# A change to a kernel

A Trainium2 kernel in raw Bass. Each change is traced through the code before it is run; then its result is given, and at the end why.

## The inputs

The reference program's inputs, by name, type and shape:

~~~text
x: float32 [16, 256, 256]
ctx_768: float32 [16, 77, 192]
mask_BxS2_bk0: bool [16, 77]
mask_BxS_bf1: bool [16, 256]
mask_BxS2_bf1: bool [16, 77]
L0_attn_W: float32 [256, 256]
L0_xattn_W_q: float32 [256, 512]
L0_xattn_W_k: float32 [192, 512]
L0_xattn_W_v: float32 [192, 512]
L0_xattn_W_o: float32 [512, 256]
L0_xattn_b_o: float32 [256]
L0_ffn_router_w: float32 [256, 8]
L0_ffn_router_b: float32 [8]
L0_ffn_W1: float32 [8, 256, 1024]
L0_ffn_b1: float32 [8, 1024]
L0_ffn_W2: float32 [8, 1024, 256]
L0_ffn_b2: float32 [8, 256]
L1_attn_ln1_g: float32 [256]
L1_attn_ln1_b: float32 [256]
L1_attn_ln2_g: float32 [256]
L1_attn_ln2_b: float32 [256]
L1_attn_time_mix_k: float32 [256]
L1_attn_time_mix_v: float32 [256]
L1_attn_time_mix_r: float32 [256]
L1_attn_time_decay: float32 [256]
L1_attn_time_first: float32 [256]
L1_attn_Wk: float32 [256, 256]
L1_attn_Wv: float32 [256, 256]
L1_attn_Wr: float32 [256, 256]
L1_attn_Wo: float32 [256, 256]
L1_attn_cmix_k: float32 [256]
L1_attn_cmix_r: float32 [256]
L1_attn_Wck: float32 [1024, 256]
L1_attn_Wcv: float32 [256, 1024]
L1_attn_Wcr: float32 [256, 256]
L1_xattn_Wq: float32 [256, 128]
L1_xattn_Wk: float32 [192, 128]
L1_xattn_Wv: float32 [192, 256]
L1_xattn_W_film_in: float32 [256, 512]
L1_xattn_b_film_in: float32 [512]
L1_xattn_W_film_out: float32 [256, 512]
L1_xattn_b_film_out: float32 [512]
L1_xattn_g_norm_in: float32 [256]
L1_xattn_b_norm_in: float32 [256]
L1_xattn_g_norm_out: float32 [256]
L1_xattn_b_norm_out: float32 [256]
L1_xattn_g_ffn: float32 [256]
L1_xattn_b_ffn: float32 [256]
L1_xattn_W1: float32 [256, 1024]
L1_xattn_b1: float32 [1024]
L1_xattn_W2: float32 [1024, 256]
L1_xattn_b2: float32 [256]
L1_xattn_log_dt: float32 [256]
L1_xattn_A_re: float32 [256, 64]
L1_xattn_A_im: float32 [256, 64]
L1_xattn_C_re: float32 [256, 64]
L1_xattn_C_im: float32 [256, 64]
L1_xattn_D_skip: float32 [256]
L1_xattn_mod_gate: float32 []
L1_ffn_weights: float32 [256, 256]
L1_ffn_scale: float32 [256]
L1_ffn_bias: float32 [256]
~~~

## The kernel

This version passes the check below. Parts that the changes do not touch are left out, as marked.

~~~python
from contextlib import ExitStack
import numpy as np
import concourse.bass as bass
from concourse import mybir
F32 = mybir.dt.float32
I32 = mybir.dt.int32
U32 = mybir.dt.uint32
U8 = mybir.dt.uint8
ALU = mybir.AluOpType
ACT = mybir.ActivationFunctionType
AX = mybir.AxisListType
P = 128
B, S, D = 16, 256, 256
KD = D // P
# ... lines 15 to 51 left out
        last = nc.vector.bn_stats(st[:, t, :], x)
# ... lines 53 to 56 left out
        last = nc.vector.bn_aggr(mv[:, t, :], st[:, t, :])
# ... lines 58 to 66 left out
def past(engine, sem, i):
    if i >= 0:
        engine.wait_ge(sem, i + 1)
def attention_and_router(nc, args, X, k, hot, xs_dram, chunks, cxT, cxU, sent, scattered):
    WINDOW, KEYS = 64, 192
    J, C, H, DH, E = 77, 192, 8, 64, 8
# ... lines 73 to 81 left out
        Wq, Wo, bo = sb("Wq", [P, KD, INNER]), sb("Wo", [P, MB, D]), sb("bo", [P, D])
        Wk, Wv = sb("Wk", [P, 2, INNER]), sb("Wv", [P, 2, INNER])
        mask, bias = sb("mask", [P, B * J], U8), sb("bias", [P, B, J])
        rw, rb, number = sb("rw", [P, KD, E]), sb("rb", [P, E]), sb("number", [P, E])
# ... lines 86 to 119 left out
        def x_of(i):
            return X[:, 2 * i:2 * i + 2, :]
# ... lines 122 to 173 left out
            def rstd(s, mv, var, out, i):
                pool.wait_ge(s["aggr"], i + 1)
                nc.gpsimd.tensor_scalar(var[:], mv[:, :, 1], EPS, None, ALU.add).then_inc(s["var"], 1)
                pool.wait_ge(s["var"], i + 1)
                nc.gpsimd.tensor_tensor(out[:], var[:], k["minus_half"][:], ALU.pow).then_inc(s["rstd"], 1)
# ... lines 179 to 222 left out
            def apply(s, mv, rs, x, h, i):
                dve.wait_ge(s["rstd"], i + 1)
                for t in range(2):
                    last = ve.tensor_scalar(h[:, t, :], x[:, t, :], mv[:, t, 0:1], rs[:, t:t + 1],
                                            ALU.subtract, ALU.mult)
                last.then_inc(s["h"], 1)
# ... lines 229 to 397 left out
            def turned(s, h, i):
                act.wait_ge(s["hTp"], i + 1)
                ac.activation(h[0], h[1], ACT.Copy).then_inc(s["hT"], 1)
            def queries(i, half):
                act.wait_ge(b[("q01", "q23")[half]], i + 1)
                ac.activation(qTB[:, 2 * half:2 * half + 2, :], p_qa[:, half, :].rearrange("p (m q) -> p m q", m=2),
                              ACT.Copy, scale=float(DH) ** -0.5).then_inc(b[("qT01", "qT23")[half]], 1)
# ... lines 405 to 494 left out
            def turn(out, h):
                for t in range(2):
                    for kb in range(KD):
                        last = te.transpose(out[:, kb, t * P:(t + 1) * P], h[:, t, kb * P:(kb + 1) * P], k["ident"][:])
                return last
# ... lines 500 to 703 left out
        tot, row = sb("tot", [P, E]), sb("row", [P, NT, E])
# ... lines 705 to 757 left out
    FB = F // P
# ... lines 759 to 764 left out
        xs, b1, b2 = sb("xs", [P, XB, D]), sb("b1", [P, 2, FB]), sb("b2", [P, 2, D])
        st, mv = sb("st", [P, 6]), sb("mv", [P, 2])
        var, rstd = sb("var", [P, 1]), sb("rstd", [P, 1])
        h, hT = sb("h", [P, D]), sb("hT", [P, 2, KD, P])
        W1, uT = sb("W1", [P, WB, KD, F]), sb("uT", [P, 2, FB, P])
# ... lines 770 to 777 left out
        gate = sb("gate", [P, 1])
# ... lines 779 to 790 left out
        row = spare[0:1, 3840:4864]
        WvT, folded = (other[:, 512 * o:512 * (o + 1)].rearrange("p (k d) -> p k d", k=2) for o in range(2))
        g_in, b_in = other[:, 1024:1280], other[:, 1280:1536]
        fwd = spare[:, 0:256]
        KT = spare[:, 1024:1536].rearrange("p (k d) -> p k d", k=KD)
        skip = spare[0:1, 1536:1792]
        spec = spare[:, 3840:4864].rearrange("p (f d) -> p f d", f=4)
# ... lines 798 to 931 left out
                ve.tensor_copy(hT[:, i % 2], p_hT[:, 0:D].rearrange("p (k q) -> p k q", k=KD)).then_inc(s["hT"], 1)
# ... lines 933 to 935 left out
                ve.tensor_tensor(xs[:, i % XB, :], xs[:, i % XB, :], b2[:, i % 2, :], ALU.add).then_inc(s["xb"], 1)
            def output(i):
                dve.wait_ge(s["yp"], i + 1)
                dve.wait_ge(s["xb"], i + 1)
                if i >= 2:
                    dve.wait_ge(dma[f"stored{i % 2}"], 16 * (i // 2))
                ve.tensor_tensor(y[:, i % 2, :], p_y[:, 0:D], xs[:, i % XB, :], ALU.add).then_inc(s["y"], 1)
# ... lines 943 to 958 left out
                ve.tensor_tensor(row[:, 0:D], row[:, 0:D], g_in[0:1, :], ALU.mult).then_inc(c["row"], 1)
# ... lines 960 to 1020 left out
            def square():
                product(t4[:, 0:2, :, :, 15:16], base.unsqueeze(4), base, 1)
                step(ve.tensor_copy(base.unsqueeze(4), t4[:, 0:2, :, :, 15:16]))
# ... lines 1024 to 1053 left out
                ve.tensor_tensor(spec[:, 3], p_k2[:, 1, D:2 * D], spec[:, 0], ALU.subtract).then_inc(c["spec"], 1)
# ... lines 1055 to 1154 left out
                    last = nc.tensor.transpose(p_hT[:, kb * P:(kb + 1) * P], h[:, kb * P:(kb + 1) * P], k["ident"][:])
# ... lines 1156 to 1225 left out
def latest(engine, *users):
    for sem, i in users:
        if 0 <= i < B:
            engine.wait_ge(sem, i + 1)
            return
def mixing_and_state_space(nc, args, k, place, ys_dram, cxT, cxU, out, ahead, lw, folded_film, folded_row, spectrum_in):
# ... lines 1232 to 1238 stand in the diff
    ROWS = ("L1_xattn_g_norm_out", "L1_xattn_b_norm_out", "L1_xattn_b2", "L1_ffn_bias")
    with ExitStack() as ctx:
        def sb(name, shape, dt=F32):
            return ctx.enter_context(nc.sbuf_tensor("E_" + name, shape, dt))
        def ps(name, shape):
            return ctx.enter_context(nc.psum_tensor("E_" + name, shape, F32))
        w = {"sign": sb("sign", [P, KD, D]), "scale": sb("scale", [P, D]), "Wvf": sb("Wvf", [P, 2, 4 * D]),
             "VW": sb("VW", [J + 1, 4 * D])}
        fourier = {"fwd": sb("fwd", [P, 2 * P]), "spec": sb("spec", [P, 4, D])}
        inv, Wq, Wk = sb("inv", [P, 2, P]), sb("Wq", [P, KD, P]), sb("Wk", [P, 2, P])
        W1, W2 = sb("W1", [P, KD, DM]), sb("W2", [P, FB, D])
# ... lines 1250 to 1254 left out
        rowb = {n: sb(n, [P, D]) for n in ROWS}
        col = {n: ahead[n] for n in COLUMNS}
        gf, bf, b1 = ahead["gf"], ahead["bf"], ahead["b1"]
# ... lines 1258 to 1267 left out
        L1, L2, LE, L3, L4, L6 = (norm(n) for n in ("1", "2", "E", "3", "4", "6"))
        v2D, rsD, v2E, rsE = (sb(n, [P, 2]) for n in ("v2D", "rs2D", "v2E", "rs2E"))
        hD, n1D, x1 = sb("hD", [P, 2, 2, D]), sb("n1D", [P, 2, D]), sb("x1", [P, 2, D])
        mix, mixB = sb("mix", [P, 3, KD, S]), sb("mixB", [P, 2, 3, KD, S])
        cmix, cmixB = sb("cmix", [P, 2, KD, S]), sb("cmixB", [P, 2, 2, KD, S])
        diff, ex4 = sb("diff", [P, KD, S]), sb("ex4", [P, 4, KD, S])
        val, gate = sb("val", [P, KD, S]), sb("gate_", [P, KD, S])
        aa, bb, pp = (sb(n, [P, KD, S]) for n in ("aa", "bb", "pp"))
        num = sb("num", [P, KD, S])
        nv = diff
        hid, gate2 = sb("hid", [P, FB, S]), sb("gate2", [P, 2, D])
        hE, u = sb("hE", [P, 2, 2, D]), sb("u", [P, 2, D])
        xT, qkT, kTz, heads = sb("xT", [P, KD, S]), sb("qkT", [P, S + J]), sb("kTz", [P, H, J]), sb("heads", [P, H, J])
        sc, wk, ex = sb("sc", [P, 2, H, J]), sb("wk", [P, 2, H, J]), sb("ex", [P, 2, H, J])
        m8 = sb("m8", [P, 4, 2, H, 8])
        nmx, sm, rs = sb("nmx", [P, 2, H]), sb("sm", [P, 2, H]), sb("rs", [P, 2, H])
        am, amT = sb("am", [P, 2, J]), sb("amT", [J + 1, S])
        fo, tB = sb("fo", [P, 2, D]), sb("tB", [P, 4, D])
        tA, tC, tD = sb("tA", [P, 4, D]), u[:], x1[:]
        n3, xb = sb("n3", [P, 2, D]), sb("xb", [P, 2, D])
        ob = tB[:, 0:2]
        p_T, p_Y = ps("pT", [P, 2, 256]), ps("pY", [P, 2, 256])
        p_K, p_U, p_S = ps("pK", [P, 4, 256]), ps("pU", [P, 4, 256]), ps("pS", [P, 2, 512])
        row = {n: rowb[n][:].unsqueeze(1).to_broadcast([P, 2, D]) for n in ROWS}
        d = semaphores(nc, ctx, "D", "init cols ag1 rs1 rsD h n1 T1 mA mB mix kp vp rp diff val gate r4 r123 ppn ex "
                       "num den inv rw state op x1 ag2 rs2 n2 xx1")
# ... lines 1294 to 1301 left out
        def x_of(t):
            a = 2 * (t % RING)
# ... lines 1304 to 1309 stand in the diff
            return p_U[:].rearrange("p q d -> p (q d)").rearrange("p (a f) -> p a f", a=2) if b % 2 else p_S[:]
        @block.sync
        def _(sp):
            def load(to, n, sem):
# ... lines 1314 to 1348 left out
            sp.dma_start(W2[:], args["L1_xattn_W2"].rearrange("(k p) o -> p k o", p=P)).then_inc(cw["wide"], 16)
            load_context(2)
# ... lines 1351 to 1357 stand in the diff
        @block.gpsimd
        def _(pool):
            g = nc.gpsimd
            steps = 0
            def chained(instruction):
                nonlocal steps
                steps += 1
                instruction.then_inc(step["pool"], 1)
# ... lines 1366 to 1402 left out
            def state(t):
# ... lines 1404 to 1413 left out
                g.tensor_tensor(aa[:], aa[:], ex4[:, 3], ALU.add).then_inc(d["state"], 1)
            def add_norm_bias(i):
                pool.wait_ge(e["h"], i + 1)
                pool.wait_ge(e["agE"], i + 1)
# ... lines 1418 to 1425 stand in the diff
                g.tensor_tensor(x_of(t), x_of(t), x1[:], ALU.add).then_inc(d["xx1"], 1)
# ... lines 1427 to 1442 left out
            for hd in range(H):
# ... lines 1444 to 1450 stand in the diff
                if n + 3 < B:
# ... lines 1452 to 1458 stand in the diff
                if t < B:
                    state(t)
# ... lines 1461 to 1466 left out
                if t < B:
                    rstd(d["ag2"], L2, d["rs2"], t, (d["n2"],))
# ... lines 1469 to 1474 stand in the diff
            steps = 0
            def chained(instruction):
                nonlocal steps
                steps += 1
                instruction.then_inc(step["dve"], 1)
# ... lines 1480 to 1516 left out
                v.tensor_tensor(mix[:], mix[:], mixB[:, (t + 1) % 2], ALU.add).then_inc(d["mix"], 1)
# ... lines 1518 to 1521 left out
                v.tensor_tensor(diff[:], pp[:], p_K[:, 0:2], ALU.subtract).then_inc(d["diff"], 1)
# ... lines 1523 to 1531 left out
                v.tensor_tensor(num[:], ex4[:, 0], aa[:], ALU.mult).then_inc(d["num"], 1)
# ... lines 1533 to 1557 left out
            def add_channel_mix(t):
                dve.wait_ge(z["cA"], t + 1)
                past(dve, z["cB"], t - 1)
                v.tensor_tensor(cmix[:], cmix[:], cmixB[:, (t + 1) % 2], ALU.add).then_inc(z["cmix"], 1)
# ... lines 1562 to 1570 left out
            def stats_E(j):
                dve.wait_ge(z["x"], j + 1)
                stats(LE, x_of(j), e["agE"])
            def keys(j):
                past(dve, e["sc"], j - 1)
                chained(v.tensor_scalar(vbias[:], vmask[:, j, :], 1.0, 1e30, ALU.subtract, ALU.mult))
                dve.wait_ge(e["qT"], j + 1)
                v.tensor_tensor(kTz[:], qkT[:, S:S + J].unsqueeze(1).to_broadcast([P, H, J]), heads[:],
                                ALU.mult).then_inc(e["kTz"], 1)
            def scores(j):
                dve.wait_ge(e["scp"], j + 1)
# ... lines 1582 to 1588 stand in the diff
            def take(j, turn):
                src = sc if turn == 0 else wk
# ... lines 1591 to 1603 left out
            def average(j):
# ... lines 1605 to 1626 left out
                last.then_inc(e["am"], 1)
            def film(j, t):
# ... lines 1629 to 1653 stand in the diff
                    settled()
                    v.tensor_tensor(tA[:, 0:4:2], tA[:, 0:4:2], tB[:, 1:4:2], ALU.subtract).then_inc(e["Y"], 1)
                    v.tensor_tensor(tA[:, 1:4:2], tA[:, 1:4:2], tB[:, 0:4:2], ALU.add).then_inc(e["Y"], 1)
# ... lines 1657 to 1678 stand in the diff
                for a in range(2):
                    dve.wait_ge(step["dve"], steps - 1 + a)
                    last = v.scalar_tensor_tensor(out=x_of(p)[:, a, :], in0=xb[:, a, :], scalar=L4["rs"][:, a:a + 1],
# ... lines 1682 to 1698 stand in the diff
                chained(v.tensor_scalar(sign, sign, 0.0, 2.0, ALU.is_ge, ALU.mult))
# ... lines 1700 to 1702 left out
                v.tensor_tensor(sign, sign, w["scale"][:].unsqueeze(1).to_broadcast([P, KD, D]),
                                ALU.mult).then_inc(f["sign"], 1)
            columns()
            stats_1(0)
            masks()
# ... lines 1708 to 1714 stand in the diff
                if n == 3:
# ... lines 1716 to 1760 left out
                if 0 <= p < B:
                    bounded(p)
                if 0 <= j < B:
# ... lines 1764 to 1769 stand in the diff
            steps = 0
            def chained(instruction):
                nonlocal steps
                steps += 1
                instruction.then_inc(step["act"], 1)
            def settled():
                act.wait_ge(step["act"], steps)
            def apply(L, x, y, sem):
                for a in range(2):
                    last = a_.activation(y[:, a, :], x[:, a, :], ACT.Identity, bias=L["nmr"][:, a:a + 1],
                                         scale=L["rs"][:, a:a + 1])
                last.then_inc(sem, 1)
            def again(h, y, r, sem):
                for a in range(2):
                    last = a_.activation(y[:, a, :], h[:, a, :], ACT.Copy, scale=r[:, a:a + 1])
                last.then_inc(sem, 1)
# ... lines 1786 to 1807 left out
            def channel_mixes_A(t):
                act.wait_ge(z["T2"], t + 1)
                affine(cmix, p_T, scaleA, biasA, 2, 3, z["cA"])
            def channel_mixes_B(t):
                past(act, z["cmix"], t - 1)
                affine(cmixB[:, t % 2], p_T, scaleB, biasB, 2, 3, z["cB"])
# ... lines 1814 to 1843 left out
            def gate_channel(t):
                act.wait_ge(z["rr"], t + 1)
                past(act, z["x"], t - 1)
                a_.activation(gate2[:], p_Y[:], ACT.Tanh, scale=0.5).then_inc(z["gate2"], 1)
            def rectify(t, half, q):
                act.wait_ge(z[f"kkp{half}{q}"], t + 1)
                a_.activation(hid[:, 4 * half + 2 * q:4 * half + 2 * q + 2, :], p_K[:, 2 * q:2 * q + 2, :],
                              ACT.Relu).then_inc(z[f"rl{half}{q}"], 1)
            def square(t, half):
                for q in range(2):
                    act.wait_ge(z[f"rl{half}{q}"], t + 1)
                part = hid[:, 4 * half:4 * half + 4, :]
# ... lines 1856 to 1872 stand in the diff
                a_.activation(qkT[:], p_T[:].rearrange("p a q -> p (a q)")[:, 0:S + J], ACT.Copy).then_inc(e["qT"], 1)
            def exps_E(j):
                act.wait_ge(e["nmx"], j + 1)
                past(act, e["am"], j - 1)
                for t in range(2):
                    for hd in range(H):
                        last = a_.activation(ex[:, t, hd, :], sc[:, t, hd, :], ACT.Exp, bias=nmx[:, t, hd:hd + 1])
                last.then_inc(e["ex"], 1)
            def keep_context(*batches):
                for b in batches:
# ... lines 1883 to 1886 left out
                    a_.activation(held[0:count, b % 2, :].rearrange("j (a f) -> j a f", a=2), context_bank(b)[0:count],
                                  ACT.Copy).then_inc(e["vc"], 1)
            def average(j):
# ... lines 1890 to 1921 stand in the diff
            n_1(0)
            act.wait_ge(d["cols"], 2)
            mixes_A(0)
# ... lines 1925 to 1931 stand in the diff
                if 0 <= c < B:
                    channel_mixes_A(c)
# ... lines 1934 to 1940 left out
                if 0 <= p < B:
                    h_6(p)
                if 0 <= c < B:
# ... lines 1944 to 1950 stand in the diff
                    n_1(t + 1)
# ... lines 1952 to 1980 left out
                    keep_context(6, 7)
# ... lines 1982 to 1988 stand in the diff
                    n_2(t)
                if 0 <= j < B:
                    film(j, 0)
                if 0 <= c < B:
                    queries(c)
                if t + 2 < B:
# ... lines 1995 to 2000 stand in the diff
            def turn(x, to=p_T):
                for a in range(2):
                    for kb in range(KD):
                        last = te.transpose(to[:, kb, a * P:(a + 1) * P], x[:, a, kb * P:(kb + 1) * P], k["ident"][:])
                return last
            def rows_times(x, W, to):
                for a in range(2):
                    for kb in range(KD):
                        last = te.matmul(to[:, a, :], x[:, kb, a * P:(a + 1) * P], W[:, kb, :],
                                         start=kb == 0, stop=kb == KD - 1)
                return last
# ... lines 2012 to 2038 left out
            def turn_2(n, c):
                pe.wait_ge(d["n2"], c + 1)
                latest(pe, (e["qT"], n - 2), (d["mB"], n))
# ... lines 2042 to 2050 stand in the diff
                    else:
                        latest(pe, (d[("ppn", "val")[bank]], n), (z[f"rl1{bank}"], n - 2))
                    for q in (2 * bank, 2 * bank + 1):
                        for kb in range(KD):
                            fb = 4 * half + q
                            last = te.matmul(p_K[:, q, :], Wck[:, kb, fb * P:(fb + 1) * P], cmix[:, 0, kb, :],
                                             start=kb == 0, stop=kb == KD - 1)
                    last.then_inc(z[f"kkp{half}{bank}"], 1)
            def channel_out(n, c, a, first, end):
                if a == 0:
                    pe.wait_ge(z["kk0"], c + 1)
                    pe.wait_ge(z["kk1"], c + 1)
                    latest(pe, (e["Yr"], n - 3), (z["gate2"], c))
                for fb in range(first, end):
                    last = te.matmul(p_Y[:, a, :], hid[:, fb, a * P:(a + 1) * P], Wcv[:, fb, :],
                                     start=fb == 0, stop=fb == FB - 1)
                if end == FB:
# ... lines 2068 to 2091 stand in the diff
                for b in tiles:
                    cols = context_rows(b)
                    to = context_bank(b)[0:cols.stop - cols.start]
# ... lines 2095 to 2098 left out
                    for q in range(2):
                        rows = slice(64 * q, 64 * q + 64)
                        last = te.matmul(to[:, q, :], cxU[rows, b % 2].rearrange("p i j -> p (i j)")[:, cols],
                                         w["Wvf"][rows, 1, q * 512:(q + 1) * 512], start=False, stop=True)
# ... lines 2103 to 2116 stand in the diff
                for q in range(2):
                    last = te.matmul(p_S[:, q, :], amT[:, t * P:(t + 1) * P], VW[j % 2][:, q * 512:(q + 1) * 512],
                                     start=True, stop=True)
# ... lines 2120 to 2142 stand in the diff
                    pe.wait_ge(e["n3T"], i + 1)
                    pe.wait_ge(e["tAB"], i + 1)
# ... lines 2145 to 2181 stand in the diff
                    pe.wait_ge(cw["wide"], 16)
                if n == 4:
                    pe.wait_ge(f["sign"], 1)
# ... lines 2185 to 2242 left out
                if 0 <= j < B:
                    film(j, 0)
                if 0 <= c < B:
# ... lines 2246 to 2251 stand in the diff
    FB = F // P
    with ExitStack() as ctx:
        def sb(name, shape, dt=F32):
            return ctx.enter_context(nc.sbuf_tensor(name, shape, dt))
        k = {"ident": sb("ident", [P, P]), "zero": sb("zero", [P, P]), "minus_half": sb("minus_half", [P, 2])}
# ... lines 2257 to 2259 left out
                 "b1": sb("b1", [P, 4 * D // P]), "tmask": sb("tmask", [P, NT], U8),
# ... lines 2261 to 2265 left out
        spectrum = nc.dram_tensor("spectrum", (P, 4, D), F32).ap()
        xs_dram = nc.dram_tensor("sorted_x", (E * B * S, D), F32).ap()
        ys_dram = nc.dram_tensor("sorted_y", (BLOCKS * P, D), F32).ap()
        with ExitStack() as early:
# ... lines 2270 to 2273 left out
            sent = {"ones": early.enter_context(nc.sbuf_tensor("C_ones", [P, P], F32)),
                    "seen": seen,
                    "rank": early.enter_context(nc.sbuf_tensor("C_rank", [P, NT], F32))}
# ... lines 2277 to 2308 left out
    forward = _np.concatenate([_np.cos(angle), _np.sin(angle)], axis=1)
# ... lines 2310 to 2316 left out
~~~

## The check

Each version is built for the chip and then run in the instruction-level simulator with its race detector on. The run must end, and the outputs must be finite and agree with the reference within bounds. A version can fail by a data race, a semaphore race, a deadlock, NaN or inf, wrong values, a read of memory that it has not written, or a refusal by the build. The simulator fills memory that was never written with NaN and refuses most reads of bytes that still belong to an earlier tile.

## Change 1, to the kernel above

~~~diff
--- before.py
+++ after.py
@@ -1232,7 +1232,6 @@
     J, C, H, DH, DM = 77, 192, 4, 32, 4 * D
     FB = DM // P
     RING = 8
-    LAST = B - 3
     ROWS_OF_PARITY = B // 2 * J
     TILES = 2 * -(-ROWS_OF_PARITY // P)
     TAKEN = float(np.float32(-3e38))
@@ -1304,6 +1303,41 @@
             return X[:, a:a + 2, :]
         def mixer_turn(t):
             return p_S[:, 0, :].rearrange("p (k q) -> p k q", k=KD) if t > 2 else p_T
+        E12, E13, E14, E15 = B - 4, B - 3, B - 2, B - 1
+        wide_S = p_S[:].rearrange("p a (q d) -> p (a q) d", q=2)
+        wide_K = p_K[:].rearrange("p q d -> p (q d)").rearrange("p (a f) -> p a f", a=2)
+        def u_of(j):
+            return mix[:, j - E14] if j >= E14 else u[:]
+        def fo_of(j):
+            return {E14: mix[:, 2], E15: mixB[:, 1, 1]}[j] if j >= E14 else fo[:]
+        def hE_of(j):
+            return mixB[:, 1, 0] if j == E15 else hE[:, j % 2]
+        def hET_of(j):
+            return num[:] if j == E15 else xT[:]
+        def xb_of(p):
+            return mixB[:, 0, p - E13] if p >= E13 else xb[:]
+        def ob_of(p):
+            return (aa, bb, pp, diff)[p - E12][:] if p >= E12 else ob
+        def h6_of(p):
+            return hD[:, p % 2] if p >= E12 else n3[:]
+        def h6T_of(p):
+            return (val, gate)[p % 2][:] if p >= E12 else xT[:]
+        def hid_of(i):
+            return ex4[:].rearrange("p a k q -> p (a k) q") if i in (E13, E15) else hid[:]
+        def scores_bank(j):
+            return wide_K if j == E15 else p_S
+        def average_bank(j):
+            return p_S[:, 0] if j >= E14 else p_T[:, 0, :]
+        def forward_bank(i):
+            return wide_S if i == E15 else p_U[:]
+        def inverse_bank(i):
+            return p_K[:, 0:2] if i >= E13 else p_Y[:]
+        def network_bank(i):
+            return p_U[:, 0:2] if i == E15 else p_Y[:]
+        def turn_6_bank(p):
+            return p_K[:, 2:4] if p >= E12 else p_T[:]
+        def project_bank(p):
+            return p_K[:, 2:4] if p >= E12 else p_U[:, 2:4]
         def context_rows(b):
             return slice(P * (b // 2), min(P * (b // 2) + P, ROWS_OF_PARITY))
         def context_bank(b):
@@ -1351,7 +1385,7 @@
             load_context(3)
             for p in range(B):
                 sp.wait_ge(f["ob"], p + 1)
-                sp.dma_start(out[p].rearrange("(s p) d -> p s d", p=P), ob).then_inc(f["out"], 16)
+                sp.dma_start(out[p].rearrange("(s p) d -> p s d", p=P), ob_of(p)).then_inc(f["out"], 16)
                 if p + 4 < B:
                     load_context(p + 4)
             sp.wait_ge(f["out"], 16 * B)
@@ -1418,8 +1452,11 @@
                 g.tensor_tensor(x_of(i), x_of(i), row["L1_xattn_b_norm_out"], ALU.add).then_inc(f["Xb"], 1)
             def add_b2(i):
                 pool.wait_ge(e["xt"], i + 1)
-                past(pool, f["x"], i - 1)
-                g.tensor_tensor(xb[:], fo[:], row["L1_xattn_b2"], ALU.add).then_inc(e["xb"], 1)
+                if i < E13:
+                    past(pool, f["x"], i - 1)
+                else:
+                    pool.wait_ge(d["mix"], B)
+                g.tensor_tensor(xb_of(i), fo_of(i), row["L1_xattn_b2"], ALU.add).then_inc(e["xb"], 1)
             def add_x1(t):
                 pool.wait_ge(d["x1"], t + 1)
                 pool.wait_ge(d["h"], t + 1)
@@ -1444,7 +1481,7 @@
                 g.memset(heads[DH * hd:DH * hd + DH, hd, :], 1.0).then_inc(d["init"], 1)
                 pool.wait_ge(d["init"], 7 + hd)
             first(1)
-            for n in range(B + 4):
+            for n in range(B):
                 t, c, i, p = n, n - 1, n - 3, n - 4
                 if 0 <= p < B:
                     rstd(f["ag4"], L4, f["rs4"], p, (f["x"],))
@@ -1452,7 +1489,7 @@
                     gather(n + 3)
                 if 0 <= p < B:
                     rstd(f["ag6"], L6, f["rs6"], p, (f["h6"],))
-                if 0 <= i < LAST:
+                if 0 <= i < E13:
                     spectrum(i)
                 if 0 <= i < B:
                     rstd(e["ag3"], L3, e["rs3"], i, (e["n3"],))
@@ -1469,6 +1506,29 @@
                     add_x1(t)
                 if t + 2 < B:
                     first(t + 2)
+            def rstd_4(p):
+                rstd(f["ag4"], L4, f["rs4"], p, (f["x"],))
+            def rstd_6(p):
+                rstd(f["ag6"], L6, f["rs6"], p, (f["h6"],))
+            def rstd_3(i):
+                rstd(e["ag3"], L3, e["rs3"], i, (e["n3"],))
+                add_b2(i)
+            rstd_4(E12)
+            add_norm_bias(E13)
+            add_norm_bias(E14)
+            rstd(e["agE"], LE, e["rsE"], E15, (e["h"],))
+            twice(LE, v2E, rsE, e["rsE2"], E15, (e["n1"],))
+            rstd_3(E13)
+            add_norm_bias(E15)
+            rstd_6(E12)
+            rstd_3(E14)
+            rstd_4(E13)
+            rstd_3(E15)
+            rstd_6(E13)
+            rstd_4(E14)
+            rstd_6(E14)
+            rstd_4(E15)
+            rstd_6(E15)
         @block.vector
         def _(dve):
             v = nc.vector
@@ -1582,7 +1642,7 @@
                 settled()
                 bias = vbias[:].unsqueeze(1).to_broadcast([P, H, J])
                 for t in range(2):
-                    last = v.scalar_tensor_tensor(out=sc[:, t], in0=p_S[:, t, 0:H * J].rearrange("p (h j) -> p h j", h=H),
+                    last = v.scalar_tensor_tensor(out=sc[:, t], in0=scores_bank(j)[:, t, 0:H * J].rearrange("p (h j) -> p h j", h=H),
                                                   scalar=float(DH) ** -0.5, in1=bias, op0=ALU.mult, op1=ALU.add)
                 last.then_inc(e["sc"], 1)
                 dve.wait_ge(e["sc"], j + 1)
@@ -1629,25 +1689,26 @@
                 if t == 0:
                     dve.wait_ge(e["n1"], j + 1)
                 dve.wait_ge(e[f"fp{t}"], j + 1)
-                chained(v.tensor_tensor(u[:, t, :], u[:, t, :], p_S[:, 0, 0:D], ALU.mult))
+                chained(v.tensor_tensor(u_of(j)[:, t, :], u_of(j)[:, t, :], p_S[:, 0, 0:D], ALU.mult))
                 settled()
-                v.tensor_tensor(u[:, t, :], u[:, t, :], p_S[:, 0, D:2 * D], ALU.add).then_inc(e["u"], 1)
+                v.tensor_tensor(u_of(j)[:, t, :], u_of(j)[:, t, :], p_S[:, 0, D:2 * D], ALU.add).then_inc(e["u"], 1)
                 dve.wait_ge(e[f"fo{t}"], j + 1)
-                v.tensor_tensor(hE[:, j % 2, t, :], hE[:, j % 2, t, :], p_S[:, 1, D:2 * D], ALU.add).then_inc(e["hs"], 1)
+                v.tensor_tensor(hE_of(j)[:, t, :], hE_of(j)[:, t, :], p_S[:, 1, D:2 * D], ALU.add).then_inc(e["hs"], 1)
             def spectrum(i):
                 dve.wait_ge(e["Up"], i + 1)
                 past(dve, e["yp"], i - 1)
                 if i >= 2:
-                    dve.wait_ge(f["out"], 16 * (i - 1))
+                    dve.wait_ge(f["out"], 16 * min(i - 1, E12))
                 past(dve, d["xx1"], min(i + 2, B - 1))
                 past(dve, d["n2"], min(i + 2, B - 1))
+                bank, tC = forward_bank(i), u_of(i)
                 for part, dst in ((0, tA[:]), (1, tB[:])):
-                    v.tensor_tensor(dst, p_U[:], fourier["spec"][:, part:part + 1, :].to_broadcast([P, 4, D]), ALU.mult)
+                    v.tensor_tensor(dst, bank, fourier["spec"][:, part:part + 1, :].to_broadcast([P, 4, D]), ALU.mult)
                 for part, dst in ((2, tC), (3, tD)):
-                    last = v.tensor_tensor(dst, p_U[:, 0:2], fourier["spec"][:, part:part + 1, :].to_broadcast([P, 2, D]),
+                    last = v.tensor_tensor(dst, bank[:, 0:2], fourier["spec"][:, part:part + 1, :].to_broadcast([P, 2, D]),
                                            ALU.mult)
                 last.then_inc(e["tAB"], 1)
-                if i >= LAST:
+                if i >= E13:
                     dve.wait_ge(e["tAB"], i + 1)
                     chained(v.tensor_tensor(tB[:, 2:4], tB[:, 2:4], tD, ALU.add))
                     chained(v.tensor_tensor(tA[:, 2:4], tA[:, 2:4], tC, ALU.add))
@@ -1657,22 +1718,25 @@
             def scale_out(i):
                 dve.wait_ge(e["yp"], i + 1)
                 dve.wait_ge(e["fo1"], i + 1)
-                v.tensor_tensor(fo[:], p_Y[:], fo[:], ALU.mult).then_inc(e["Yr"], 1)
+                fo = fo_of(i)
+                v.tensor_tensor(fo, inverse_bank(i), fo, ALU.mult).then_inc(e["Yr"], 1)
                 dve.wait_ge(e["Yr"], i + 1)
                 dve.wait_ge(e["hs"], 2 * i + 2)
-                v.tensor_tensor(fo[:], fo[:], hE[:, i % 2], ALU.add).then_inc(e["xt"], 1)
+                v.tensor_tensor(fo, fo, hE_of(i), ALU.add).then_inc(e["xt"], 1)
                 dve.wait_ge(e["xt"], i + 1)
+                past(dve, e["rs3"], i - 1)
                 stats(L3, fo, e["ag3"])
             def add_network(p):
                 dve.wait_ge(e["ffp"], 2 * p + 2)
                 dve.wait_ge(e["xb"], p + 1)
-                v.tensor_tensor(xb[:], p_Y[:], xb[:], ALU.add).then_inc(f["xf"], 1)
+                xb = xb_of(p)
+                v.tensor_tensor(xb, network_bank(p), xb, ALU.add).then_inc(f["xf"], 1)
                 dve.wait_ge(f["xf"], p + 1)
                 stats(L4, xb, f["ag4"])
             def norm_out(p):
                 dve.wait_ge(f["rs4"], p + 1)
                 dve.wait_ge(f["Xb"], p + 1)
-                gO = rowb["L1_xattn_g_norm_out"]
+                gO, xb = rowb["L1_xattn_g_norm_out"], xb_of(p)
                 for a in range(2):
                     chained(v.scalar_tensor_tensor(out=xb[:, a, :], in0=xb[:, a, :], scalar=L4["mv"][:, a, 0:1], in1=gO[:],
                                                    op0=ALU.subtract, op1=ALU.mult))
@@ -1682,17 +1746,21 @@
                                                   in1=x_of(p)[:, a, :], op0=ALU.mult, op1=ALU.add)
                 last.then_inc(f["x"], 1)
                 dve.wait_ge(f["x"], p + 1)
+                past(dve, f["rs6"], p - 1)
                 stats(L6, x_of(p), f["ag6"])
             def output(p):
                 dve.wait_ge(f["zp"], p + 1)
-                if p:
+                if p >= E12:
+                    dve.wait_ge(d["state"], B)
+                elif p:
                     dve.wait_ge(f["out"], 16 * p)
-                v.tensor_tensor(ob, p_U[:, 2:4], row["L1_ffn_bias"], ALU.add).then_inc(f["z"], 1)
+                v.tensor_tensor(ob_of(p), project_bank(p), row["L1_ffn_bias"], ALU.add).then_inc(f["z"], 1)
             def bounded(p):
                 dve.wait_ge(f["z"], p + 1)
-                chained(v.tensor_scalar(ob, ob, 100.0, -100.0, ALU.min, ALU.max))
+                z = ob_of(p)
+                chained(v.tensor_scalar(z, z, 100.0, -100.0, ALU.min, ALU.max))
                 settled()
-                v.tensor_tensor(ob, ob, x_of(p), ALU.add).then_inc(f["ob"], 1)
+                v.tensor_tensor(z, z, x_of(p), ALU.add).then_inc(f["ob"], 1)
             def sign_and_scale():
                 sign = w["sign"][:]
                 dve.wait_ge(lw["rows"], 16 * (len(ROWS) + 2))
@@ -1708,7 +1776,7 @@
             stats_1(1)
             dve.wait_ge(d["init"], 4)
             add_mix(0)
-            for n in range(B + 4):
+            for n in range(B):
                 t, c, j, i, p = n, n - 1, n - 2, n - 3, n - 4
                 if n == 1:
                     dve.wait_ge(d["init"], 10)
@@ -1764,6 +1832,49 @@
                     film(j, 0)
                 if 0 <= c < B:
                     keys(c)
+            film(E13, 1)
+            add_network(E12)
+            add_channel_mix(E15)
+            spectrum(E13)
+            scores(E14)
+            take(E14, 0)
+            take(E14, 1)
+            take(E14, 2)
+            finish(E15)
+            stats_E(E15)
+            scale_out(E13)
+            take(E14, 3)
+            keys(E15)
+            average(E14)
+            scores(E15)
+            take(E15, 0)
+            take(E15, 1)
+            take(E15, 2)
+            film(E14, 0)
+            take(E15, 3)
+            film(E14, 1)
+            average(E15)
+            spectrum(E14)
+            film(E15, 0)
+            film(E15, 1)
+            scale_out(E14)
+            norm_out(E12)
+            spectrum(E15)
+            add_network(E13)
+            scale_out(E15)
+            norm_out(E13)
+            output(E12)
+            bounded(E12)
+            add_network(E14)
+            norm_out(E14)
+            output(E13)
+            bounded(E13)
+            add_network(E15)
+            norm_out(E15)
+            output(E14)
+            bounded(E14)
+            output(E15)
+            bounded(E15)
         @block.scalar
         def _(act):
             a_ = nc.scalar
@@ -1856,17 +1967,30 @@
                 a_.activation(part, part, ACT.Square).then_inc(z[f"kk{half}"], 1)
             def h_E(j):
                 act.wait_ge(e["rsE"], j + 1)
-                past(act, e["xt"], j - 2)
-                apply(LE, x_of(j), hE[:, j % 2], e["h"])
+                if j == E15:
+                    act.wait_ge(d["mix"], B)
+                else:
+                    past(act, e["xt"], j - 2)
+                apply(LE, x_of(j), hE_of(j), e["h"])
             def n_E(j):
                 act.wait_ge(e["h"], j + 1)
                 act.wait_ge(e["rsE2"], j + 1)
-                if j >= 1:
+                if j >= E14:
+                    act.wait_ge(d["rp"], B)
+                elif j >= 1:
                     act.wait_ge(e["Y"], 2 * j)
-                again(hE[:, j % 2], u, rsE, e["n1"])
-            def turned(sem, to, i):
-                act.wait_ge(sem, i + 1)
-                a_.activation(xT[:], p_T[:], ACT.Copy).then_inc(to, 1)
+                again(hE_of(j), u_of(j), rsE, e["n1"])
+            def turned_6(p):
+                act.wait_ge(f["T6"], p + 1)
+                if p >= E12:
+                    act.wait_ge(d["state"], B)
+                    act.wait_ge(d["rw"], B)
+                a_.activation(h6T_of(p), turn_6_bank(p), ACT.Copy).then_inc(f["h6T"], 1)
+            def turned_E(j):
+                act.wait_ge(e["Th"], j + 1)
+                if j == E15:
+                    act.wait_ge(d["op"], B)
+                a_.activation(hET_of(j), p_T[:], ACT.Copy).then_inc(e["hT"], 1)
             def queries(j):
                 act.wait_ge(e["qk"], j + 1)
                 past(act, e["kTz"], j - 1)
@@ -1890,32 +2014,41 @@
                 act.wait_ge(e["amp"], j + 1)
                 if j == 0:
                     act.wait_ge(d["init"], 10)
-                a_.activation(amT[0:J, :], p_T[0:J, 0, :], ACT.Copy).then_inc(e["amT"], 1)
+                a_.activation(amT[0:J, :], average_bank(j)[0:J, 0:S], ACT.Copy).then_inc(e["amT"], 1)
             def film(j, t):
-                past(act, e["xb"], j - 1)
+                if j < E14:
+                    past(act, e["xb"], j - 1)
+                elif t == 0:
+                    act.wait_ge(d["mix"], B)
                 act.wait_ge(e[f"fp{t}"], j + 1)
-                a_.activation(fo[:, t, :], p_S[:, 1, 0:D], ACT.Copy).then_inc(e[f"fo{t}"], 1)
+                a_.activation(fo_of(j)[:, t, :], p_S[:, 1, 0:D], ACT.Copy).then_inc(e[f"fo{t}"], 1)
             def n_3(i):
                 act.wait_ge(e["rs3"], i + 1)
                 past(act, e["T3"], i - 1)
-                apply(L3, fo, n3, e["n3"])
+                apply(L3, fo_of(i), n3, e["n3"])
             def turned_3(i):
                 act.wait_ge(e["T3"], i + 1)
                 for kb in range(KD):
                     last = a_.activation(xT[:, kb, :], p_T[:, kb, :], ACT.Identity, bias=bf[:, kb:kb + 1], scale=gf[:, kb:kb + 1])
                 last.then_inc(e["n3T"], 1)
             def gelu(i, half):
+                if i == E13:
+                    act.wait_ge(d["state"], B)
                 for bank in range(2):
                     act.wait_ge(e[f"gp{half}{bank}"], i + 1)
                     for q in (2 * bank, 2 * bank + 1):
                         fb = 4 * half + q
-                        last = a_.activation(hid[:, fb, :], p_U[:, q, :], ACT.Gelu, bias=b1[:, fb:fb + 1])
+                        last = a_.activation(hid_of(i)[:, fb, :], forward_bank(i)[:, q, :], ACT.Gelu, bias=b1[:, fb:fb + 1])
                     last.then_inc(e[f"g{half}{bank}"], 1)
             def h_6(p):
                 act.wait_ge(f["rs6"], p + 1)
-                past(act, e["T3"], p)
-                past(act, f["T6"], p - 1)
-                apply(L6, x_of(p), n3, f["h6"])
+                if p >= E12:
+                    act.wait_ge(d["x1"], B)
+                    act.wait_ge(f["T6"], p - 1)
+                else:
+                    past(act, e["T3"], p)
+                    past(act, f["T6"], p - 1)
+                apply(L6, x_of(p), h6_of(p), f["h6"])
             act.wait_ge(lw["columns"], 16 * (len(COLUMNS) + 3))
             a_.activation(decay[:], col["time_decay"][:], ACT.Exp).then_inc(d["cols"], 1)
             h_1(0)
@@ -1925,7 +2058,7 @@
             mixes_B(0)
             h_1(1)
             keep_context(0, 1)
-            for n in range(B + 4):
+            for n in range(B):
                 t, c, j, i, p = n, n - 1, n - 2, n - 3, n - 4
                 if t < B:
                     fall_4(t)
@@ -1944,7 +2077,7 @@
                     rectify(c, 0, 0)
                     rectify(c, 0, 1)
                 if 0 <= p < B:
-                    turned(f["T6"], f["h6T"], p)
+                    turned_6(p)
                 if t < B:
                     exps_D(t)
                 if t + 1 < B:
@@ -1982,7 +2115,7 @@
                 if n == 1:
                     keep_context(9)
                 if 0 <= c < B:
-                    turned(e["Th"], e["hT"], c)
+                    turned_E(c)
                 if 0 <= j < B:
                     average(j)
                 if t < B:
@@ -1995,6 +2128,48 @@
                     h_1(t + 2)
                 if 0 <= j < B:
                     film(j, 1)
+            channel_mixes_A(E15)
+            n_E(E14)
+            channel_mixes_B(E15)
+            rectify(E15, 0, 0)
+            rectify(E15, 0, 1)
+            square(E15, 0)
+            rectify(E15, 1, 0)
+            rectify(E15, 1, 1)
+            square(E15, 1)
+            gate_channel(E15)
+            exps_E(E14)
+            h_E(E15)
+            turned_E(E15)
+            n_E(E15)
+            queries(E15)
+            n_3(E13)
+            turned_3(E13)
+            average(E14)
+            exps_E(E15)
+            film(E14, 0)
+            gelu(E13, 0)
+            gelu(E13, 1)
+            film(E14, 1)
+            average(E15)
+            film(E15, 0)
+            film(E15, 1)
+            n_3(E14)
+            turned_3(E14)
+            h_6(E12)
+            gelu(E14, 0)
+            turned_6(E12)
+            n_3(E15)
+            gelu(E14, 1)
+            h_6(E13)
+            turned_3(E15)
+            gelu(E15, 0)
+            gelu(E15, 1)
+            turned_6(E13)
+            h_6(E14)
+            turned_6(E14)
+            h_6(E15)
+            turned_6(E15)
         @block.tensor
         def _(pe):
             te = nc.tensor
@@ -2042,9 +2217,13 @@
                 turn(n3).then_inc(z["T2"], 1)
             def receptance(n, c):
                 pe.wait_ge(z["cmix"], c + 1)
+                if c == E15:
+                    pe.wait_ge(f["xf"], E12 + 1)
                 latest(pe, (d["gate"], n), (f["xf"], n - 4), (d["x1"], n - 1))
                 rows_times(cmix[:, 1], Wcr, p_Y).then_inc(z["rr"], 1)
             def channel(n, c, half):
+                if c == E15 and not half:
+                    pe.wait_ge(z["cmix"], c + 1)
                 for bank in range(2):
                     if half:
                         pe.wait_ge(z[f"rl0{bank}"], c + 1)
@@ -2068,24 +2247,31 @@
                     last.then_inc(z["vv" if a else "vv0"], 1)
             def turn_E(n, j):
                 pe.wait_ge(e["h"], j + 1)
-                latest(pe, (e["n3T"], n - 3), (d["mB"], n + 1))
-                turn(hE[:, j % 2]).then_inc(e["Th"], 1)
+                if j == E15:
+                    pe.wait_ge(z["cB"], B)
+                else:
+                    latest(pe, (e["n3T"], n - 3), (d["mB"], n + 1))
+                turn(hE_of(j)).then_inc(e["Th"], 1)
             def queries_keys(j):
                 pe.wait_ge(e["hT"], j + 1)
-                past(pe, e["amT"], j - 1)
+                if j < E15:
+                    past(pe, e["amT"], j - 1)
                 for kb in range(KD):
-                    te.matmul(p_T[:, 0, :], Wq[:, kb, :], xT[:, kb, :], start=kb == 0, stop=kb == KD - 1)
+                    te.matmul(p_T[:, 0, :], Wq[:, kb, :], hET_of(j)[:, kb, :], start=kb == 0, stop=kb == KD - 1)
                 rows = slice(64 * (j % 2), 64 * (j % 2) + 64)
                 te.matmul(p_T[:, 1, 0:J], Wk[:, 0, :], cxT[:, j % 2, j // 2, :], start=True, stop=False)
                 te.matmul(p_T[:, 1, 0:J], Wk[rows, 1, :], cxU[rows, j % 2, j // 2, :], start=False, stop=True).then_inc(e["qk"], 1)
             def scores(j):
                 pe.wait_ge(e["qT"], j + 1)
                 pe.wait_ge(e["kTz"], j + 1)
-                past(pe, e["hs"], 2 * j - 1)
+                if j < E15:
+                    past(pe, e["hs"], 2 * j - 1)
+                else:
+                    pe.wait_ge(e["Yr"], E13 + 1)
                 if j == 0:
                     pe.wait_ge(e["vc"], TILES)
                 for t in range(2):
-                    last = te.matmul(p_S[:, t, 0:H * J], qkT[:, t * P:(t + 1) * P], kTz[:].rearrange("p h j -> p (h j)"),
+                    last = te.matmul(scores_bank(j)[:, t, 0:H * J], qkT[:, t * P:(t + 1) * P], kTz[:].rearrange("p h j -> p (h j)"),
                                      start=True, stop=True)
                 last.then_inc(e["scp"], 1)
             def context(*tiles):
@@ -2103,14 +2289,18 @@
                     last.then_inc(e["vcp"], 1)
             def turn_average(n, j):
                 pe.wait_ge(e["am"], j + 1)
-                latest(pe, (e["hT"], n - 1), (e["n3T"], n - 3), (d["mB"], n + 1))
+                if j >= E14:
+                    pe.wait_ge(e["hs"], 2 * j)
+                else:
+                    latest(pe, (e["hT"], n - 1), (e["n3T"], n - 3), (d["mB"], n + 1))
                 for t in range(2):
-                    last = te.transpose(p_T[0:J, 0, t * P:(t + 1) * P], am[:, t, :], k["ident"][:])
+                    last = te.transpose(average_bank(j)[0:J, t * P:(t + 1) * P], am[:, t, :], k["ident"][:])
                 last.then_inc(e["amp"], 1)
             def film(j, t):
                 if t == 0:
                     pe.wait_ge(e["amT"], j + 1)
-                    latest(pe, (d["mB"], j + 3))
+                    if j < E14:
+                        latest(pe, (d["mB"], j + 3))
                     pe.wait_ge(cw[f"vw{j % 2}"], 16 * (j // 2 + 2))
                 else:
                     pe.wait_ge(e["hs"], 2 * j + 1)
@@ -2120,23 +2310,38 @@
                 last.then_inc(e[f"fp{t}"], 1)
             def forward(i):
                 pe.wait_ge(e["u"], 2 * i + 2)
-                past(pe, e["g11"], i - 1)
+                if i == E15:
+                    pe.wait_ge(e["hs"], 2 * i + 2)
+                else:
+                    past(pe, e["g11"], i - 1)
                 for a in range(2):
                     for part in range(2):
-                        last = te.matmul(p_U[:, 2 * a + part, :], fourier["fwd"][:, part * P:(part + 1) * P], u[:, a, :],
+                        last = te.matmul(forward_bank(i)[:, 2 * a + part, :], fourier["fwd"][:, part * P:(part + 1) * P], u_of(i)[:, a, :],
                                          start=True, stop=True)
                 last.then_inc(e["Up"], 1)
             def inverse(n, i):
                 pe.wait_ge(e["Y"], 2 * i + 2)
-                latest(pe, (z["gate2"], n - 1), (d["gate"], n), (f["xf"], n - 4))
+                if i == E13:
+                    pe.wait_ge(z["rl10"], B)
+                elif i == E14:
+                    pe.wait_ge(e["sc"], B)
+                elif i == E15:
+                    pe.wait_ge(e["Yr"], E14 + 1)
+                else:
+                    latest(pe, (z["gate2"], n - 1), (d["gate"], n), (f["xf"], n - 4))
                 for a in range(2):
                     for part in range(2):
-                        last = te.matmul(p_Y[:, a, :], inv[:, part, :], tA[:, 2 * a + part, :],
+                        last = te.matmul(inverse_bank(i)[:, a, :], inv[:, part, :], tA[:, 2 * a + part, :],
                                          start=part == 0, stop=part == 1)
                 last.then_inc(e["yp"], 1)
             def turn_3(n, i):
                 pe.wait_ge(e["n3"], i + 1)
-                latest(pe, (f["h6T"], n - 4), (z["cB"], n - 1))
+                if i == E13:
+                    pe.wait_ge(e["qT"], B)
+                elif i > E13:
+                    pe.wait_ge(e["n3T"], i)
+                else:
+                    latest(pe, (f["h6T"], n - 4), (z["cB"], n - 1))
                 turn(n3).then_inc(e["T3"], 1)
             def hidden(i, half):
                 if not half:
@@ -2145,37 +2350,50 @@
                 for bank in range(2):
                     if half:
                         pe.wait_ge(e[f"g0{bank}"], i + 1)
-                    elif bank:
+                    elif bank and i < E13:
                         past(pe, f["z"], i - 1)
                     for q in (2 * bank, 2 * bank + 1):
                         fb = 4 * half + q
                         for kb in range(KD):
-                            last = te.matmul(p_U[:, q, :], W1[:, kb, fb * P:(fb + 1) * P], xT[:, kb, :],
+                            last = te.matmul(forward_bank(i)[:, q, :], W1[:, kb, fb * P:(fb + 1) * P], xT[:, kb, :],
                                              start=kb == 0, stop=kb == KD - 1)
                     last.then_inc(e[f"gp{half}{bank}"], 1)
             def network(n, i, a, first, end):
                 if a == 0:
-                    latest(pe, (d["x1"], n), (z["g2"], n - 1), (e["Yr"], n - 3))
+                    if i == E13:
+                        pe.wait_ge(z["g2"], B)
+                    elif i == E14:
+                        pe.wait_ge(f["xf"], E13 + 1)
+                    elif i == E15:
+                        pe.wait_ge(e["g11"], E14 + 1)
+                    else:
+                        latest(pe, (d["x1"], n), (z["g2"], n - 1), (e["Yr"], n - 3))
                 for fb in range(first, end):
                     if a == 0 and fb % 2 == 0:
                         pe.wait_ge(e[f"g{fb // 4}{fb // 2 % 2}"], i + 1)
-                    last = te.matmul(p_Y[:, a, :], hid[:, fb, a * P:(a + 1) * P], W2[:, fb, :],
+                    last = te.matmul(network_bank(i)[:, a, :], hid_of(i)[:, fb, a * P:(a + 1) * P], W2[:, fb, :],
                                      start=fb == 0, stop=fb == FB - 1)
                 if end == FB:
                     last.then_inc(e["ffp"], 1)
             def turn_6(n, p):
                 pe.wait_ge(f["h6"], p + 1)
-                latest(pe, (z["cB"], n - 1), (e["qT"], n - 2), (e["amT"], n - 3), (e["n3T"], n - 4))
-                turn(n3).then_inc(f["T6"], 1)
+                if p == E12:
+                    pe.wait_ge(e["sc"], B)
+                elif p > E12:
+                    pe.wait_ge(f["z"], p)
+                else:
+                    latest(pe, (z["cB"], n - 1), (e["qT"], n - 2), (e["amT"], n - 3), (e["n3T"], n - 4))
+                turn(h6_of(p), turn_6_bank(p)).then_inc(f["T6"], 1)
             def project(n, p):
                 pe.wait_ge(f["h6T"], p + 1)
-                latest(pe, (e["tAB"], n - 3), (e["g11"], n - 4))
-                rows_times(xT, w["sign"], p_U[:, 2:4]).then_inc(f["zp"], 1)
+                if p < E12:
+                    latest(pe, (e["tAB"], n - 3), (e["g11"], n - 4))
+                rows_times(h6T_of(p), w["sign"], project_bank(p)).then_inc(f["zp"], 1)
             pe.wait_ge(lw["second"], 16)
             context(0, 1)
             turn_1(-1, 0)
             pe.wait_ge(lw["kvr"], 48)
-            for n in range(B + 4):
+            for n in range(B):
                 t, c, j, i, p = n, n - 1, n - 2, n - 3, n - 4
                 if n == 3:
                     pe.wait_ge(lw["third"], 64)
@@ -2246,6 +2464,51 @@
                     queries_keys(c)
                 if 0 <= j < B:
                     film(j, 1)
+            turn_2(B, E15)
+            scores(E14)
+            forward(E13)
+            channel(B, E15, 0)
+            channel(B, E15, 1)
+            receptance(B, E15)
+            channel_out(B, E15, 0, 0, FB)
+            channel_out(B, E15, 1, 0, FB)
+            inverse(B, E13)
+            turn_E(B, E15)
+            queries_keys(E15)
+            scores(E15)
+            turn_3(B, E13)
+            turn_average(B, E14)
+            hidden(E13, 0)
+            film(E14, 0)
+            hidden(E13, 1)
+            film(E14, 1)
+            forward(E14)
+            turn_average(B, E15)
+            film(E15, 0)
+            network(B, E13, 0, 0, FB)
+            film(E15, 1)
+            inverse(B, E14)
+            forward(E15)
+            network(B, E13, 1, 0, FB)
+            turn_3(B, E14)
+            hidden(E14, 0)
+            turn_6(B, E12)
+            inverse(B, E15)
+            hidden(E14, 1)
+            project(B, E12)
+            turn_3(B, E15)
+            network(B, E14, 0, 0, FB)
+            hidden(E15, 0)
+            network(B, E14, 1, 0, FB)
+            hidden(E15, 1)
+            turn_6(B, E13)
+            network(B, E15, 0, 0, FB)
+            network(B, E15, 1, 0, FB)
+            project(B, E13)
+            turn_6(B, E14)
+            project(B, E14)
+            turn_6(B, E15)
+            project(B, E15)
 def build(nc, args, out):
     E, F = 8, 1024
     BLOCKS = (B * S + E * (P - 1)) // P
~~~

### Trace

1. Hunks in diff order, with B = 16, so E12..E15 = 12..15.
- `LAST` goes. Helpers arrive that pick buffers for the tail: `u_of`, `fo_of`, `hE_of`, `hET_of`, `xb_of`, `ob_of`, `h6_of`, `h6T_of`, `hid_of`. Others pick banks: `scores_bank`, `average_bank`, `forward_bank`, `inverse_bank`, `network_bank`, `turn_6_bank`, `project_bank`.
- sync: the output DMA reads `ob_of(p)`.
- pool: `add_b2` uses `xb_of`/`fo_of` and waits `d["mix"]` ≥ 16 for i ≥ 13. The loop shortens to `range(B)` and a tail is written out.
- vector: `scores`, `film`, `spectrum`, `scale_out`, `add_network`, `norm_out`, `output`, `bounded` take the helpers. The loop shortens and a tail follows.
- scalar: `h_E`, `n_E`, `turned_6`, `turned_E`, `average`, `film`, `n_3`, `gelu`, `h_6` take the helpers. The loop shortens and a tail follows.
- tensor: `receptance`, `channel`, `turn_E`, `queries_keys`, `scores`, `turn_average`, `film`, `forward`, `inverse`, `turn_3`, `hidden`, `network`, `turn_6`, `project` get tail cases. The loop shortens and a tail follows.

2. Loop end. At n = 15: t = 15, c = 14, j = 13, i = 12, p = 11. Tail counts: the vector tail holds `add_network` 12..15, `spectrum` and `scale_out` 13..15, `norm_out`/`output`/`bounded` 12..15, `film(E13, 1)` and `film` 14, 15 in both halves. The pool tail holds `rstd_4`/`rstd_6` 12..15, `rstd_3` 13..15, `add_norm_bias` 13..15. The tensor tail holds `inverse`, `turn_3`, `forward` 13..15 and `turn_6`, `project` 12..15. Nothing is missing or doubled.

3. Shapes. `mix` is [P, 3, KD, S]; `mix[:, 0]` is [P, 2, 256], the shape of `u`. `ex4` rearranged is [P, 8, 256], as `hid`. `wide_K` is [P, 2, 512], so H*J = 308 columns stay inside one 2 KiB bank. `average_bank` is `p_S[:, 0]`, 512 wide, and `[0:J, 0:S]` cuts the two transposes out. No new operand goes to pool in PSUM: `add_b2` reads `fo_of(i)`, in SBUF.

4. Is `p_T` safe early in the tail? `turn_2(B, E15)` fills it, the scalar engine reads it in `channel_mixes_A` and `channel_mixes_B`, and `turn_E` waits `z["cB"]` ≥ 16. `queries_keys(15)` waits `e["hT"]` ≥ 16, which `turned_E` gives after its read. `turn_3(13)` waits `e["qT"]` ≥ 16. Closed.

5. Is `n3` overwritten before `turn_2(B, E15)` reads it? `n_3(E13)` stands after `channel_mixes_A(E15)` on the scalar queue, and that waits `z["T2"]` ≥ 16. Closed.

6. Is `p_K` safe for `inverse(13)` and `scores(15)`? `inverse` waits `z["rl10"]` ≥ 16 for bank 0. Bank 1 is last read by `rectify(E15, 1, 1)`; `channel_out` waits `z["kk1"]` ≥ 16, and `square` waits `rl11` before that. `scores(15)` waits `e["Yr"]` ≥ 14. The memory is ordered, provided the queue gets that far.

7. Tensor tail waits, in queue order, with n = B = 16:
- `turn_2(B, E15)`: `d["n2"]` ≥ 16, then `latest` takes `(e["qT"], 14)`, a wait for 15. `queries(14)` is in the scalar loop. Passes.
- `scores(E14)`: `qT` ≥ 15, `kTz` ≥ 15, `hs` ≥ 28. Vector `film(E13, 1)` is first in its tail and gives 28. Passes.
- `forward(E13)`: `u` ≥ 28, likewise from `film(E13, 1)`; `g11` ≥ 13 is from the loop. Passes.
- `channel(B, E15, 0)`: `cmix` ≥ 16. Vector `add_channel_mix(E15)` follows `add_network(E12)`. Passes.
- `receptance`: `xf` ≥ 13, from `add_network(E12)`. Passes.
- `channel_out(B, E15, 0, 0, FB)`: examined next.

8. `channel_out` is not altered. With a == 0 it runs
`pe.wait_ge(z["kk0"], c + 1)`, `pe.wait_ge(z["kk1"], c + 1)`, then `latest(pe, (e["Yr"], n - 3), (z["gate2"], c))`.
`latest` takes the first pair with `0 <= i < B`. Here n - 3 = 13, which qualifies, so the wait is `e["Yr"]` ≥ 14, and `gate2` is not considered.

9. Who raises `Yr` to 14? The printed increment is in `scale_out`: `v.tensor_tensor(fo, inverse_bank(i), fo, ALU.mult).then_inc(e["Yr"], 1)`. It is one per i, since the next line waits `e["Yr"]` ≥ i + 1. So the fourteenth comes from `scale_out(E13)`. That begins with `dve.wait_ge(e["yp"], i + 1)`, `yp` ≥ 14.

10. Who raises `yp` to 14? `inverse(B, E13)` does, by `last.then_inc(e["yp"], 1)`, one per call. In the tensor tail the order is
`receptance(B, E15)`, `channel_out(B, E15, 0, 0, FB)`, `channel_out(B, E15, 1, 0, FB)`, `inverse(B, E13)`.
The `inverse` stands behind the wait on the same queue. The Trainium skill's picture of the architecture says each engine has its own instruction stream and program counter, so the blocked wait keeps the later matmuls from being issued. TensorE's reordering pulls only LDWEIGHTS ahead, and does not help.

11. Could the loop supply the count? At n = 15, i = 12, so `scale_out(12)` gives `Yr` = 13 and `inverse(15, 12)` gives `yp` = 13. Neither reaches 14. The old schedule had `inverse(n, i)` wait for `(z["gate2"], n - 1)` and `channel_out` wait for `(e["Yr"], n - 3)`: the order was receptance, inverse, channel output. The old placement itself is in omitted lines, but those two waits fit only that order. The new tail gave `inverse(E13)` the `p_K` bank and moved it behind, while the `Yr` wait stayed.

12. A second look at the vector side: `finish(E15)` stands before `scale_out(E13)`. Its body is omitted, so whether it also needs `channel_out` is not settled; the cycle of steps 8 to 10 does not depend on it.

13. Remaining tail places. `turn_average(14)` waits `hs` ≥ 28 before writing `p_S[:, 0]`, and `am` ≥ 15 covers the score read. `hidden(15)` uses `wide_S` after `forward(15)` waited `hs` ≥ 32. `network(15)` in `p_U[:, 0:2]` waits `g11` ≥ 15. `project` for p ≥ 12 reuses `p_K[:, 2:4]` after `h6T`. None fails on these lines, and all stand behind the stall.

14. Weighing. Tensor waits for `Yr` ≥ 14, vector for `yp` ≥ 14, and the only instruction that gives `yp` 14 is behind the tensor wait. This holds on every schedule. The accesses made before it, in steps 4 to 7, are ordered by printed waits. The forecast is a deadlock at `channel_out(B, E15, 0, 0, FB)`.

Verdict before the run: it deadlocks (chance of passing: 3 in 100).

### Result

The version deadlocked.

~~~text
DeadlockException: Deadlock detected!
simulate(): machine quiescent with 40 timeline(s) still parked — deadlock:
  Core 0: DVE waits for PE, PE waits for DVE.
  Core 0: DVE is stuck at I-17934 (EventSemaphore, just before kernel.py:1625): Dc_vv (Sem156) is 15 and must be >= 16. PE I-23146 (Matmult, kernel.py:2244) would add 1, but comes 15 instructions after I-23131, where PE is stuck.
  Core 0: PE is stuck at I-23131 (Matmult, k
~~~

## Trying a fix

Steps 8 to 10 found this cycle. The message ties in so: PE is parked in `channel_out`, and DVE waits for `Dc_vv` ≥ 16 at 15, likely in the left-out body of `finish(E15)`, before `scale_out(E13)`. The text is cut before PE's semaphore. The tail needs `gate2` ≥ 16 instead.

~~~diff
--- before.py
+++ after.py
@@ -2240,5 +2240,8 @@
                     pe.wait_ge(z["kk0"], c + 1)
                     pe.wait_ge(z["kk1"], c + 1)
-                    latest(pe, (e["Yr"], n - 3), (z["gate2"], c))
+                    if c == E15:
+                        pe.wait_ge(z["gate2"], B)
+                    else:
+                        latest(pe, (e["Yr"], n - 3), (z["gate2"], c))
                 for fb in range(first, end):
                     last = te.matmul(p_Y[:, a, :], hid[:, fb, a * P:(a + 1) * P], Wcv[:, fb, :],
~~~

`inverse(B, E13)` now writes `p_K`, so the last reader of `p_Y` before `channel_out` is `gate_channel(E15)`, whose count reaches 16 after `receptance` without any later tensor work. The sixteenth `vv` can then release the vector queue. The printed tail orders show no second cycle if `nmx` is raised in an early `take`. The main risk is a reused buffer, such as `mix` or `mixB`, with a left-out user; that leaves the odds favourable. Chance of passing: 82 in 100.

The patched version passed the check.

In the simulator the run confirms that the `gate2` wait frees both queues and that no second fault follows; the patched version was not run on a chip. It cures the fault and keeps the order and the banks of the change's tail. "Steps 8 to 10 found this cycle" holds for PE's half: they close it through `yp`, the message through `Dc_vv`. Placing that wait in `finish`, and an early `nmx`, were guesses at left-out lines.

## Why change 1 failed

An engine's stream is issued in order, by the Trainium skill's picture of the architecture, and only LDWEIGHTS is pulled ahead; so a wait whose supplier needs a later instruction of the same queue never ends. Here PE stops at the first matmul of `channel_out(B, E15, 0, 0, FB)`: I-23146 raises `vv` 15 instructions later, at the end of the sixteen matmuls of the two calls. The message says that PE waits for DVE, and of that call's three waits only the one on `Yr` is raised by DVE. DVE cannot reach `scale_out(E13)`, because it waits for the `vv` that the second `channel_out` call raises. Before the change `inverse` wrote `p_Y` and, as its `gate2` wait suggests, stood ahead of `channel_out`, so `Yr` could arrive and guarded that bank. A chip would hang too (not run).

The trace in hindsight. The PE wait was reached in steps 8 to 10: `latest` takes index 13, and the supplier of `Yr` 14 cannot run. One statement of step 14 is false: "vector for `yp` ≥ 14". The message has DVE stopped earlier, on `Dc_vv` ≥ 16, before `scale_out(E13)` could wait for `yp`. The `yp` cycle is real in the code but lies behind that stop. Step 12 left the body of `finish` open; the message shows that a vector wait needs `channel_out`, and that this wait stands in `finish` is very likely, though its lines are not printed. Step 11 inferred the old placement from two waits, since the loop's lines are omitted. The pass of the patched version fits step 13, which found no further fault, in the simulator.

To carry over. When a software-pipelined loop's tail is written out in a new order, recompute every wait in the unedited helpers too: for each, find the call that supplies the count and check that it does not stand behind the waiting call on its own queue, or behind a wait on another engine that only an instruction after the waiting call can release.
